# A change to a kernel

A Trainium2 kernel in raw Bass. Each change is traced through the code before it is run; then its result is given, and at the end why.

## The inputs

From the reference program:

~~~python
kernel_name = 'mk_xattn_seq_d4_seqx_r8_8b941d'
~~~

The reference program's inputs, by name, type and shape:

~~~text
x: float32 [8, 256, 256]
ctx_1024: float32 [8, 1601, 128]
pos_1xS: int32 [1, 256]
mask_BxS_ik0: int32 [8, 256]
mask_BxS2_bk0: bool [8, 1601]
L0_xattn_ln_in_w: float32 [256]
L0_xattn_ln_post_attn_w: float32 [256]
L0_xattn_ln_post_cross_w: float32 [256]
L0_xattn_v_qkv: float32 [256, 768]
L0_xattn_l_qkv: float32 [256, 768]
L0_xattn_v_dense: float32 [256, 256]
L0_xattn_l_dense: float32 [256, 256]
L0_xattn_cq_w: float32 [256, 128]
L0_xattn_ckv_w: float32 [128, 256]
L0_xattn_cdense_w: float32 [128, 256]
L0_xattn_v_gate: float32 [256, 688]
L0_xattn_v_up: float32 [256, 688]
L0_xattn_v_down: float32 [688, 256]
L0_xattn_l_gate: float32 [256, 688]
L0_xattn_l_up: float32 [256, 688]
L0_xattn_l_down: float32 [688, 256]
L1_xattn_ln_q_g: float32 [256]
L1_xattn_ln_q_b: float32 [256]
L1_xattn_Wq: float32 [256, 1024]
L1_xattn_Wkv: float32 [128, 2048]
L1_xattn_Wo: float32 [1024, 256]
L1_xattn_attn_gate: float32 [1]
L1_xattn_ln_ff_g: float32 [256]
L1_xattn_ln_ff_b: float32 [256]
L1_xattn_W1: float32 [256, 1024]
L1_xattn_W2: float32 [1024, 256]
L1_xattn_ff_gate: float32 [1]
L2_xattn_W_mem: float32 [256, 128]
L2_xattn_W_gate: float32 [256, 512]
L2_xattn_b_gate: float32 [256]
L2_xattn_norm_w: float32 [256]
L3_xattn_W_mem: float32 [256, 128]
L3_xattn_W_gate: float32 [256, 512]
L3_xattn_b_gate: float32 [256]
L3_xattn_norm_w: float32 [256]
~~~

## The kernel

This version passes the check below. Parts that the changes do not touch are left out, as marked.

~~~python
import numpy as np
import concourse.bass as bass
from concourse import mybir
from contextlib import ExitStack
F32, F32R, BF16 = mybir.dt.float32, mybir.dt.float32r, mybir.dt.bfloat16
I32, U8 = mybir.dt.int32, mybir.dt.uint8
ACT, ALU, AX = mybir.ActivationFunctionType, mybir.AluOpType, mybir.AxisListType
P = 128
B, S, D = 8, 256, 256
DC = D // P
C = 128
NK = 1601
KT = -(-NK // P)
KLAST = NK - (KT - 1) * P
NKP = NK + NK % 2
MW = -(-NKP // 4)
NC = 4
KCH = [(i * (NKP // 8 * 2), NKP // 8 * 2 if i < NC - 1 else NKP - i * (NKP // 8 * 2)) for i in range(NC)]
# ... lines 19 to 22 left out
NP = NH // 2
# ... lines 24 to 35 left out
    def sem(self, name):
        self.sems.append(self.nc.alloc_semaphore(f"{self.name}_{name}"))
        return self.sems[-1]
    def sems2(self, name):
        return [self.sem(f"{name}{k}") for k in range(2)]
    def sb(self, name, shape, dt=F32):
        return self.stack.enter_context(self.nc.sbuf_tensor(f"{self.name}_{name}", shape, dt, side=self.side))
# ... lines 43 to 61 left out
        self.eng, self.sem, self.n = eng, sem, before
# ... lines 63 to 144 left out
        self.src = src
# ... lines 146 to 330 left out
    def batch(b, p, last=False):
# ... lines 332 to 354 left out
def self_attention(nc, c, ph, early, ahead_, out_d):
    with ph:
# ... lines 357 to 365 left out
        max_ready, maxed, negmax_ready, diag_ready = (ph.sem(n) for n in ("max_ready", "maxed", "negmax_ready", "diag_ready"))
# ... lines 367 to 372 left out
        with nc.Block() as block:
# ... lines 374 to 465 left out
            def _(pe):
                prime(pe, max_ready, s0_ready, s1_ready, av_ready, sum_ready)
                def maxima(u, jj):
# ... lines 469 to 479 left out
                    for i in range(2):
                        o = max_ps[i][:].rearrange("p (t s) -> p t s", t=2)[:, :, 0:P]
                        nc.tensor.matmul(o, c["ident_b"][:], c["causal"][:, 0, 0:P].unsqueeze(1).to_broadcast([P, 2, P]),
                                         start=False, stop=True).then_inc(max_ready, 1)
# ... lines 484 to 541 left out
class MaskedContext:
    def __init__(self, nc, ph, src, c, masked_d):
        self.nc, self.src, self.c, self.masked_d = nc, src, c, masked_d
# ... lines 545 to 547 left out
        self.ct = ph.sb("ct", [P, 2, NKP])
# ... lines 549 to 560 left out
    def load(self, sp, b):
        if b >= 2:
            sp.wait_ge(self.read, b - 1)
        sp.dma_start(self.ct[:, b % 2, :], self.src["ctx_t"][b]).then_inc(self.loaded[b % 2], 16)
# ... lines 565 to 568 left out
    def scalar_step(self, act, b):
# ... lines 570 to 572 left out
        self.nc.scalar.activation(self.split[:, 0], self.out[:], ACT.Copy).then_inc(self.hi_ready, 1)
    def pool_step(self, pool, b):
        pool.wait_ge(self.hi_ready, b + 1)
        self.nc.gpsimd.tensor_tensor(self.split[:, 1], self.out[:], self.split[:, 0], ALU.subtract).then_inc(self.lo_ready, 1)
# ... lines 577 to 614 left out
        self.src, self.x_d, self.self_d = src, x_d, self_d
# ... lines 616 to 626 left out
def first_layer_output(nc, c, ph, early, ahead, x1_d, q_d):
    with ph:
# ... lines 629 to 638 left out
        pr_ready, high_ready, pr_copied = ph.sem("pr_ready"), ph.sem("high_ready"), ph.sem("pr_copied")
        def batch(j):
            return j if 0 <= j < B else None
        def wait(eng, sem, n):
            if n > 0:
                eng.wait_ge(sem, n)
        with nc.Block() as block:
            @block.sync
            def _(sp):
# ... lines 648 to 650 left out
                for j in range(-1, B + 1):
# ... lines 652 to 660 left out
                    if q is not None:
                        sp.wait_ge(pr_copied, 2 * q + 2)
                        sp.dma_start(q_d[q], pr[:, q % 2].bitcast(F32)).then_inc(q_stored[q % 2], 16)
# ... lines 664 to 672 left out
            def _(act):
# ... lines 674 to 684 left out
                def query_high(b, m):
                    act.wait_ge(pr_ready, 2 * b + m + 1)
                    wait(act, pr_copied, 2 * b + m - 1)
# ... lines 688 to 699 left out
            def _(dve):
                def split_experts(b):
# ... lines 702 to 707 left out
                    nc.vector.tensor_tensor(ae[:, b % 2, 1], at[:, b % 2], ae[:, b % 2, 0], ALU.subtract).then_inc(ae_ready, 1)
# ... lines 709 to 723 left out
                def query_low(b, m):
                    dve.wait_ge(high_ready, 2 * b + m + 1)
                    wait(dve, q_stored[b % 2], 16 * (b // 2))
                    nc.vector.scalar_tensor_tensor(pr[:, b % 2, 2 * m:2 * m + 2],
                                                   pr_ps[(2 * b + m) % 4][:].rearrange("p (m s) -> p m s", m=2), c["low"][:, 0:1],
                                                   high[:, m], ALU.mult, ALU.add).then_inc(pr_copied, 1)
# ... lines 730 to 743 left out
            def _(pe):
# ... lines 745 to 759 left out
                def project(b):
                    pe.wait_ge(xn_ready, b + 1)
                    for m in range(2):
                        wait(pe, pr_copied, 2 * b + m - 3)
# ... lines 764 to 779 left out
class Cross0Early:
    def __init__(self, ph, src, q_d):
        self.src, self.q_d = src, q_d
        self.ct, self.wk, self.wv = ph.sb("ct", [P, 2, NKP]), ph.sb("wk", [P, NG * P]), ph.sb("wv", [P, C])
# ... lines 784 to 789 left out
    def load_context(self, sp):
        sp.dma_start(self.ct[:, 0], self.src["ctx_t"][0]).then_inc(self.loaded[0], 16)
        sp.dma_start(self.wk[:], self.src["ck_stack"]).then_inc(self.w_ready, 16)
        sp.dma_start(self.wv[:], self.src["cv"]).then_inc(self.w_ready, 16)
    def queries(self, sp, b, g):
        for j in range(4):
            r = slice(32 * j, 32 * j + 32)
            sp.dma_start(self.qd[r, g, j % 2].bitcast(F32), self.q_d[b, r, g, :]).then_inc(self.q_loaded[g % 2], 16)
# ... lines 798 to 801 left out
    def context_chunk(self, nc, pool, c, b, p, i):
        keys, w = slice(KCH[i][0], KCH[i][0] + KCH[i][1]), KCH[i][1]
# ... lines 804 to 808 left out
    def fill(self, nc, pool, c):
# ... lines 810 to 818 left out
        nc.gpsimd.tensor_tensor(self.wk_lo[:], self.wk[:], self.wk_hi[:], ALU.subtract).then_inc(self.wl_ready, 1)
# ... lines 820 to 822 left out
def cross_attention_0(nc, src, c, ph, early, ahead_, out_d):
    with ph:
        ct, wk, wv, c_hi, c_lo, wk_hi, wk_lo = early.ct, early.wk, early.wv, early.c_hi, early.c_lo, early.wk_hi, early.wk_lo
# ... lines 826 to 838 left out
        max_ready, maxed, negmax_ready, diag_ready, shift_ready, shifted = (
            ph.sem(n) for n in ("max_ready", "maxed", "negmax_ready", "diag_ready", "shift_ready", "shifted"))
        s_ready, probs_ready, probs_used, av_copied, sum_ready, rsum_ready, out_ready = (
            ph.sem(n) for n in ("s_ready", "probs_ready", "probs_used", "av_copied", "sum_ready", "rsum_ready", "out_ready"))
        NM = 4 * NC
# ... lines 844 to 849 left out
        K_SET, V_SET, SHIFT_SET, SUM_SET = (1, 1), (0, 1), 1, 1
# ... lines 851 to 860 left out
        with nc.Block() as block:
            @block.sync
            def _(sp):
                prime(sp, *stored)
                def load(b, p):
                    counted(sp, probs_used, (b - 1) * NG * KT)
                    sp.dma_start(ct[:, p], src["ctx_t"][b]).then_inc(loaded[p], 16)
# ... lines 868 to 923 left out
            def _(act):
# ... lines 925 to 948 left out
                def exponentials(of_tile, r):
                    (b, p, g, n), t = of_tile
                    w = width(t)
                    act.wait_ge(s_ready, (n * KT + t) * 2 + r + 1 + PRIME)
                    if r == 0:
                        act.wait_ge(probs_used, n * KT + t - 3 + PRIME)
# ... lines 955 to 1006 left out
            def _(dve):
# ... lines 1008 to 1014 left out
                def maxima(u, q):
# ... lines 1016 to 1019 left out
                    dve.wait_ge(max_ready, n * NM + q + 1 + PRIME)
# ... lines 1021 to 1024 left out
                def negative_maxima(u, j):
                    b, p, g, n = u
                    dve.wait_ge(maxed, n * NM + 8 * j + 8 + PRIME)
# ... lines 1028 to 1035 left out
                def copy_av(u):
                    b, p, g, n = u
                    dve.wait_ge(probs_used, (n + 1) * KT + PRIME)
# ... lines 1039 to 1078 left out
            def _(pe):
                prime(pe, kp_ready, vp_ready, max_ready, shift_ready, s_ready, probs_used, sum_ready)
                pe.wait_ge(w_ready, 32)
                def k_chunk(u, i, h):
# ... lines 1083 to 1087 left out
                    o, cols, keys = m_ps[K_SET[i]][:, h * 512:h * 512 + w], slice(g * P, (g + 1) * P), slice(k0, k0 + w)
                    nc.tensor.matmul(o, wk_hi[:, cols], c_hi[:, p, keys], start=True, stop=False)
                    nc.tensor.matmul(o, wk_hi[:, cols], c_lo[:, p, keys], start=False, stop=False)
                    nc.tensor.matmul(o, wk_lo[:, cols], c_hi[:, p, keys], start=False, stop=True).then_inc(kp_ready, 1)
# ... lines 1092 to 1098 left out
                def maxima(u, q):
# ... lines 1100 to 1108 left out
                    last.then_inc(max_ready, 1)
# ... lines 1110 to 1116 left out
                def scores(of_tile):
# ... lines 1118 to 1121 left out
                    for r in range(2):
                        k = g * KT * 2 + 2 * t + r
                        pe.wait_ge(probs_ready, b * NG * KT * 2 + (k - 2 if k > 2 else (-1, 0, 0)[k]) + PRIME)
                        nc.tensor.matmul(s_ps[bank(of_tile, r)][0:w], ks[ROWS[r], g, t * P:t * P + w], qd[ROWS[r], g],
                                         start=True, stop=True).then_inc(s_ready, 1)
                def values(of_tile):
# ... lines 1128 to 1136 left out
                    last.then_inc(probs_used, 1)
                def max_item(nxt, after, q):
# ... lines 1139 to 1145 left out
                    else:
                        pe.wait_ge(maxed, n * NM + FREED[q] + PRIME)
                    maxima(nxt, q)
                def max_after_item(nxt, after, q):
                    if q < 2:
                        pe.wait_ge(maxed, nxt[3] * NM + 15 + q + PRIME)
                    elif q == 4:
                        pe.wait_ge(shifted, nxt[3] + 1 + PRIME)
                    else:
                        pe.wait_ge(maxed, after[3] * NM + FREED[q] + PRIME)
# ... lines 1156 to 1164 left out
                def ahead(u):
# ... lines 1166 to 1181 left out
                    pe.wait_ge(maxed, NM + PRIME)
                    shift(u)
                    for q in range(7):
                        if q == 1:
                            pe.wait_ge(shifted, 1 + PRIME)
                        elif q:
                            pe.wait_ge(maxed, NM + FREED_AHEAD[q] + PRIME)
# ... lines 1189 to 1192 left out
                def step(u, nxt):
                    b, p, g, n = u
                    after = nxt and following(nxt, NG)
                    for t in range(1, KT + 1):
# ... lines 1197 to 1205 left out
                        if nxt and t == shift_at:
                            pe.wait_ge(maxed, (after[3] * NM + 2 if after else nxt[3] * NM + 16) + PRIME)
# ... lines 1208 to 1216 left out
                        if nxt and nxt[2] == 0 and t == v_at:
                            pe.wait_ge(maxed, nxt[3] * NM + 11 + PRIME)
# ... lines 1219 to 1224 left out
                    if after:
                        pe.wait_ge(maxed, after[3] * NM + 5 + PRIME)
# ... lines 1227 to 1235 left out
class Cross1Early:
    def __init__(self, ph, src, q_d):
        self.src, self.q_d = src, q_d
# ... lines 1239 to 1242 left out
    def queries(self, sp, b, g):
        sp.dma_start(self.qp[:, g % 2], self.q_d[b, :, g, :]).then_inc(self.q_loaded[g % 2], 16)
def cross_attention_1(nc, c, ph, early, ahead_, masked_d, out_d):
    with ph:
# ... lines 1247 to 1250 left out
        q_hi, q_lo, shf = (ph.sb(n, [P, 2, S], F32R) for n in ("q_hi", "q_lo", "shf"))
# ... lines 1252 to 1265 left out
        max_ready, maxed, negmax_ready, diag_ready, shift_ready, shifted = (
            ph.sem(n) for n in ("max_ready", "maxed", "negmax_ready", "diag_ready", "shift_ready", "shifted"))
        s_ready, probs_ready, probs_used, added, av_copied, sum_ready, rsum_ready, out_ready = (
            ph.sem(n) for n in ("s_ready", "probs_ready", "probs_used", "added", "av_copied", "sum_ready", "rsum_ready", "out_ready"))
        NM = 4 * NC
        EARLY = 2 * PRIME
        ROWS = (slice(0, 64), slice(64, P))
        SETS = [range(t, min(t + 2, KT)) for t in range(0, KT, 2)]
        NS = len(SETS)
        K_BANK, V_BANK, SHIFT_BANK, SUM_BANK = (2, 1, 0, 2), (0, 2, 0, 1), 1, 1
# ... lines 1276 to 1293 left out
        with nc.Block() as block:
            @block.sync
            def _(sp):
# ... lines 1297 to 1305 left out
                def ahead(u):
                    for i, (k0, width_) in enumerate(KCH):
                        keys = slice(k0, k0 + width_)
# ... lines 1309 to 1329 left out
            def _(pool):
                prime(pool, added, added, q_ready, out_ready)
                def queries_low(u):
                    b, p, g, n = u
                    pool.wait_ge(qh_ready, n + 1 + PRIME)
                    nc.gpsimd.tensor_tensor(q_lo[:, g % 2], qp[:, g % 2], q_hi[:, g % 2], ALU.subtract).then_inc(q_ready, 1)
# ... lines 1336 to 1368 left out
            def _(act):
# ... lines 1370 to 1372 left out
                for part in range(2):
                    cols = slice(part * NP * P, (part + 1) * NP * P)
                    nc.scalar.activation(w_hi[:, cols], w[:, cols], ACT.Copy).then_inc(w_hi_ready, 1)
                def k_high(u, i):
# ... lines 1377 to 1380 left out
                    nc.scalar.activation(k_hi[:, g % 2, k0:k0 + w], r_ps[K_BANK[i]][:, 0:w], ACT.Copy).then_inc(kh_ready, 1)
                def v_tile(hb, t, ps):
# ... lines 1383 to 1388 left out
                    nc.scalar.activation(v[0:w, h, t], ps[0:w], ACT.Copy).then_inc(v_ready, 1)
                def exponential(u, t):
# ... lines 1391 to 1394 left out
                    act.wait_ge(s_ready, n * NS + s + 1 + PRIME)
                    act.wait_ge(probs_used, number - NPB + 1 + EARLY)
# ... lines 1397 to 1400 left out
                def copy_av(u):
                    b, p, g, n = u
                    act.wait_ge(probs_used, (n + 1) * KT + EARLY)
                    act.wait_ge(out_ready, n + PRIME)
                    nc.scalar.activation(av[:], av_ps[:, 0:S], ACT.Copy).then_inc(av_copied, 1)
# ... lines 1406 to 1453 left out
            def _(dve):
                prime(dve, k_ready, qh_ready, maxed, negmax_ready, diag_ready, shifted)
                for part in range(2):
                    cols = slice(part * NP * P, (part + 1) * NP * P)
                    dve.wait_ge(w_hi_ready, part + 1)
                    nc.vector.tensor_tensor(w_lo[:, cols], w[:, cols], w_hi[:, cols], ALU.subtract).then_inc(w_lo_ready, 1)
# ... lines 1460 to 1468 left out
                def k_low(u, i):
# ... lines 1470 to 1472 left out
                    nc.vector.tensor_tensor(k_lo[:, g % 2, k0:k0 + w], r_ps[K_BANK[i]][:, 0:w],
                                            k_hi[:, g % 2, k0:k0 + w], ALU.subtract).then_inc(k_ready, 1)
                def maxima(u, q):
# ... lines 1476 to 1480 left out
                    dve.wait_ge(max_ready, n * NM + q + 1 + PRIME)
                    nc.vector.tensor_reduce(partmax[:, m, i:i + 1], r_ps[MAX_BANK[q]][:, 0:KCH[i][1]], AX.X, ALU.max
                                            ).then_inc(maxed, 1)
                def diagonals(u):
                    b, p, g, n = u
                    dve.wait_ge(maxed, (n + 1) * NM + PRIME)
# ... lines 1487 to 1531 left out
            def _(pe):
                prime(pe, kp_ready, vp_ready, max_ready, shift_ready, s_ready, probs_used, probs_used, sum_ready)
                def k_chunk(u, i):
# ... lines 1535 to 1542 left out
                    o, cols, keys = r_ps[K_BANK[i]][:, 0:w], slice(g * P, g * P + P), slice(k0, k0 + w)
                    nc.tensor.matmul(o, w_hi[:, cols], c_hi[:, p, keys], start=True, stop=False)
                    nc.tensor.matmul(o, w_hi[:, cols], c_lo[:, p, keys], start=False, stop=False)
                    nc.tensor.matmul(o, w_lo[:, cols], c_hi[:, p, keys], start=False, stop=True).then_inc(kp_ready, 1)
                def v_tile(hb, t, ps):
# ... lines 1548 to 1551 left out
                    o, cols, keys = ps[0:w], slice(NP * P + h * 512, NP * P + h * 512 + 512), slice(t * P, t * P + w)
                    nc.tensor.matmul(o, c_hi[:, p, keys], w_hi[:, cols], start=True, stop=False)
                    nc.tensor.matmul(o, c_hi[:, p, keys], w_lo[:, cols], start=False, stop=False)
                    nc.tensor.matmul(o, c_lo[:, p, keys], w_hi[:, cols], start=False, stop=True).then_inc(vp_ready, 1)
                def maxima(u, q):
# ... lines 1557 to 1563 left out
                    nc.tensor.matmul(r_ps[MAX_BANK[q]][:, 0:w], q_hi[ROWS[h], g % 2, t * P:(t + 1) * P],
                                     k_hi[ROWS[h], g % 2, k0:k0 + w], start=True, stop=True).then_inc(max_ready, 1)
# ... lines 1566 to 1572 left out
                def scores(u, s):
# ... lines 1574 to 1580 left out
                    for t in SETS[s]:
                        w, keys = width(t), slice(t * P, t * P + width(t))
# ... lines 1583 to 1591 left out
                    last.then_inc(s_ready, 1)
                def values(u, s):
                    b, p, g, n = u
                    for t in SETS[s]:
# ... lines 1596 to 1604 left out
                        last.then_inc(probs_used, 1)
# ... lines 1606 to 1612 left out
                def ahead(u):
# ... lines 1614 to 1630 left out
                    pe.wait_ge(maxed, NM + PRIME)
# ... lines 1632 to 1640 left out
                def max_pair(u, nxt, j, before):
                    n = nxt[3]
                    for q in (2 * j, 2 * j + 1):
# ... lines 1644 to 1653 left out
                        else:
                            pe.wait_ge(maxed, n * NM + MAX_FREED[q] + PRIME)
# ... lines 1656 to 1662 left out
                def value_item(u, nxt, hb, t, j):
                    if j < 2:
                        pe.wait_ge(maxed, nxt[3] * NM + (6, 15)[j] + PRIME)
# ... lines 1666 to 1670 left out
                def key_item(u, after, i):
                    n = after[3] - 1
                    if i < 3:
                        pe.wait_ge(maxed, n * NM + (10, 14, 16)[i] + PRIME)
# ... lines 1675 to 1677 left out
                def slot(u, nxt, s, before):
# ... lines 1679 to 1700 left out
                    if s == 0 and before:
                        if nxt:
                            pe.wait_ge(maxed, nxt[3] * NM + 2 + PRIME)
# ... lines 1704 to 1717 left out
        self.src, self.cross_d, self.x1_d = src, cross_d, x1_d
# ... lines 1719 to 1727 left out
def first_layer_tail(nc, src, c, ph, early, ahead_, masked_d, x3_d, q_d):
# ... lines 1729 to 1731 left out
    with ph:
# ... lines 1733 to 1744 left out
        VAR_C, VAR_A = slice(0, S), slice(S, 2 * S)
# ... lines 1746 to 1754 left out
        xs_ready, xq_ready, pr_ready, pr_copied = (ph.sem(n) for n in ("xs_ready", "xq_ready", "pr_ready", "pr_copied"))
# ... lines 1756 to 1758 left out
        def wait(eng, sem, n):
            if n > 0:
                eng.wait_ge(sem, n)
        with nc.Block() as block:
            @block.sync
            def _(sp):
# ... lines 1765 to 1772 left out
                for j in range(B + 2):
# ... lines 1774 to 1783 left out
                    if batch(j - 2) is not None:
# ... lines 1785 to 1788 left out
                        sp.wait_ge(pr_copied, (j - 1) * KP)
                        sp.dma_start(q_d[j - 2], pr[:]).then_inc(q_stored, 16)
# ... lines 1791 to 1813 left out
            def _(act):
# ... lines 1815 to 1831 left out
                def copy_query(b, m):
                    act.wait_ge(pr_ready, b * KP + m + 1)
                    wait(act, q_stored, 16 * b)
                    nc.scalar.activation(pr[:, 2 * m:2 * m + 2], pr_ps[m % 2][:].rearrange("p (m s) -> p m s", m=2), ACT.Copy
                                         ).then_inc(pr_copied, 1)
                inverse_a(0)
                for j in range(B + 2):
                    h, n, q1, q2 = batch(j), batch(j + 1), batch(j - 1), batch(j - 2)
# ... lines 1840 to 1844 left out
                    if q2 is not None:
                        for m in range(2):
                            copy_query(q2, m)
# ... lines 1848 to 1851 left out
                    if q2 is not None:
                        for m in range(2, KP):
                            copy_query(q2, m)
            @block.vector
            def _(dve):
# ... lines 1857 to 1862 left out
                def experts(b):
# ... lines 1864 to 1875 left out
                    nc.vector.tensor_tensor(xe[:, b % 2, 1], xn[:], xe[:, b % 2, 0], ALU.subtract).then_inc(xe_ready, 1)
# ... lines 1877 to 1887 left out
                def centre(b):
                    dve.wait_ge(mean_ready, b + 1)
                    dve.wait_ge(x3_ready, b + 1)
                    nc.vector.tensor_tensor(xc[:], x3[:, b % 2], stat_ps[:, VAR_C].unsqueeze(1).to_broadcast([P, DC, S]), ALU.subtract
# ... lines 1892 to 1924 left out
            def _(pe):
# ... lines 1926 to 1974 left out
                def project(b, m):
# ... lines 1976 to 1979 left out
                    wait(pe, pr_copied, b * KP + m - 1)
# ... lines 1981 to 1988 left out
                for j in range(B + 2):
                    h, n, q1, q2 = batch(j), batch(j + 1), batch(j - 1), batch(j - 2)
# ... lines 1991 to 2001 left out
                    if q2 is not None:
                        for m in range(KP):
                            project(q2, m)
# ... lines 2005 to 2008 left out
        self.ph, self.src, self.attn_d, self.x3_d = ph, src, attn_d, x3_d
# ... lines 2010 to 2020 left out
def second_layer_tail(nc, src, c, ph, early, ahead_, x5_d, q_d):
    KH = FF1 // P
    NH_ = KH // 2
    with ph:
        early.second_buffers()
        wa, at, x3 = early.wa, early.at, early.x3
        w1, w2, wp = ph.sb("w1", [P, DC, FF1]), ph.sb("w2", [P, KH, D]), ph.sb("wp", [P, DC, C])
# ... lines 2028 to 2030 left out
        hid, x5, pr = ph.sb("hid", [P, KH, S]), ph.sb("x5", [P, 2, DC, S]), ph.sb("pr", [P, 2, S])
# ... lines 2032 to 2039 left out
        in_ready, hid_ready, down_ready, x5_ready, pr_ready, pr_copied = (
            ph.sem(n) for n in ("in_ready", "hid_ready", "down_ready", "x5_ready", "pr_ready", "pr_copied"))
        def batch(j):
            return j if 0 <= j < B else None
        def wait(eng, sem, n):
            if n > 0:
                eng.wait_ge(sem, n)
        with nc.Block() as block:
            @block.sync
            def _(sp):
# ... lines 2050 to 2061 left out
                for j in range(B + 1):
                    if batch(j + 3) is not None:
                        load(j + 3)
                    if batch(j) is not None:
                        sp.wait_ge(x5_ready, j + 1)
                        sp.dma_start(x5_d[j], x5[:, j % 2]).then_inc(x_stored[j % 2], 16)
                    if batch(j - 1) is not None:
                        sp.wait_ge(pr_copied, j)
                        sp.dma_start(q_d[j - 1], pr[:, (j - 1) % 2]).then_inc(q_stored[(j - 1) % 2], 16)
# ... lines 2071 to 2085 left out
            def _(act):
# ... lines 2087 to 2099 left out
                def copy_query(b):
                    act.wait_ge(pr_ready, b + 1)
                    wait(act, q_stored[b % 2], b // 2 * 16)
                    nc.scalar.activation(pr[:, b % 2], pr_ps[:, 0:S], ACT.Copy).then_inc(pr_copied, 1)
# ... lines 2104 to 2113 left out
            def _(dve):
# ... lines 2115 to 2119 left out
                def centre(b):
# ... lines 2121 to 2123 left out
                    nc.vector.tensor_tensor(xc[:], x4[:, b % 3], stat_ps[:, 0:S].unsqueeze(1).to_broadcast([P, DC, S]), ALU.subtract
# ... lines 2125 to 2136 left out
                def output(b):
# ... lines 2138 to 2140 left out
                    nc.vector.scalar_tensor_tensor(x5[:, b % 2], out_ps[:].rearrange("p (m s) -> p m s", m=DC), c["tanh_gate"][:, 1:2],
# ... lines 2142 to 2155 left out
            def _(pe):
# ... lines 2157 to 2200 left out
                def project(b):
# ... lines 2202 to 2204 left out
                    wait(pe, pr_copied, b)
                    for k in range(DC):
                        last = nc.tensor.matmul(pr_ps[:, 0:S], wp[:, k], x5[:, b % 2, k], start=(k == 0), stop=(k == DC - 1))
# ... lines 2208 to 2224 left out
                        attend(n2)
                    if q is not None:
                        project(q)
                    if h is not None:
                        down(h)
# ... lines 2230 to 2238 stand in the diff
    def first_weights(self, sp):
        for k, layer in enumerate(("L2", "L3")):
            sp.dma_start(self.wm[:, k], self.src[layer + "_mem_t"]).then_inc(self.w_ready, 16)
            sp.dma_start(self.wg[:, k], self.src[layer + "_gate"]).then_inc(self.w_ready, 16)
        sp.dma_start(self.wp[:], self.src["L3_mem"]).then_inc(self.w_ready, 16)
    def context(self, sp, b):
        self.keys(sp, b)
        self.values(sp, b)
    def items(self, sp, b):
# ... lines 2248 to 2256 stand in the diff
        sp.dma_start(self.x5[:, b % 4], self.x_d[b]).then_inc(self.values_loaded[b % 4], 16)
    def round_first(self, nc, pool, c):
        one = c["ones"][:, 0:1]
        pool.wait_ge(self.keys_loaded[0], 32)
        nc.gpsimd.tensor_tensor(self.q2_r[:, 0], self.q2[:, 0], one.to_broadcast([P, S]), ALU.mult).then_inc(self.q_rounded, 1)
        pool.wait_ge(self.q_rounded, 1)
        nc.gpsimd.tensor_tensor(self.ct_r[:, 0], self.ct[:, 0], one.to_broadcast([P, NKP]), ALU.mult).then_inc(self.rounded, 1)
def memory_layers(nc, src, c, ph, early, out_d):
    ORDER = [(2, b) for b in range(4)] + [(3, b) for b in range(4)] + [(2, b) for b in range(4, B)] + [(3, b) for b in range(4, B)]
    NI = len(ORDER)
    AT = {item: j for j, item in enumerate(ORDER)}
    SLOTS = [range(t, min(t + 2, KT)) for t in range(0, KT, 2)]
    NS = len(SLOTS)
    NM = 2 * NC
    with ph:
# ... lines 2272 to 2278 stand in the diff
        probs, acc = ph.sb("probs", [P, 4, 2, S]), ph.sb("acc", [P, 2, 2, S])
        av, ln_sum, rsum = (ph.sb(n, [P, S]) for n in ("av", "ln_sum", "rsum"))
        mem, mc = ph.sb("mem", [P, 2, S]), ph.sb("mc", [P, 2, DC, S])
        e, e1, g, gm = (ph.sb(n, [P, DC, S]) for n in ("e", "e1", "g", "gm"))
        f, sq = ph.sb("f", [P, 2, DC, S]), ph.sb("sq", [P, DC, S])
        ln_var, rs, out = ph.sb("ln_var", [P, S]), ph.sb("rs", [P, S]), ph.sb("out", [P, 2, DC, S])
        s_ps, max_ps, av_ps = ph.banks("s", 3), ph.banks("max", 2), ph.banks("av", 1)[0]
        g0_ps, g1_ps = ph.banks("g0", 1)[0], ph.banks("g1", 1)[0]
        b_ready, stored = ph.sem("b_ready"), ph.sems2("stored")
        max_ready, maxed, negmax_ready, diag_ready = (
            ph.sem(n) for n in ("max_ready", "maxed", "negmax_ready", "diag_ready"))
        s_ready, probs_ready, probs_used, added, av_copied = (
            ph.sem(n) for n in ("s_ready", "probs_ready", "probs_used", "added", "av_copied"))
        sum_ready, ln_ready, rsum_ready, mem_ready, mcp_ready, mc_ready, gp_ready, e_ready = (
            ph.sem(n) for n in ("sum_ready", "ln_ready", "rsum_ready", "mem_ready", "mcp_ready", "mc_ready", "gp_ready", "e_ready"))
        e1_ready, g_ready, gm_ready, f_ready, sq_ready, var_ready, lnv_ready, rs_ready, out_ready = (
# ... lines 2295 to 2300 stand in the diff
        def wait(eng, sem, n):
            if n > 0:
                eng.wait_ge(sem, n)
        def projected(j):
            return sum(1 for layer, b in ORDER[:max(j + 1, 0)] if layer == 2)
        def finished(j):
            return sum(1 for layer, b in ORDER[:max(j + 1, 0)] if layer == 3)
        with nc.Block() as block:
# ... lines 2309 to 2316 stand in the diff
                    if b >= 4:
                        wait(sp, f_ready, AT[2, b - 4] + 1)
                    early.values(sp, b)
                    early.stream(sp, b)
                def store(b):
                    n = finished(AT[3, b]) - 1
                    sp.wait_ge(out_ready, AT[3, b] + 1)
                    sp.dma_start(out_d[b], out[:, n % 2]).then_inc(stored[n % 2], 16)
                for b in range(2, B):
                    load_keys(b)
                    load_values(b)
# ... lines 2328 to 2332 left out
            def _(pool):
                def add(j, s):
                    n, w = j * NS + s, width(SLOTS[s][-1])
# ... lines 2336 to 2339 left out
                    else:
                        pool.wait_ge(added, j * (NS - 1) + s - 1)
# ... lines 2342 to 2348 left out
                def fuse(j):
                    layer, b = ORDER[j]
                    x = x5 if layer == 2 else x6
                    pool.wait_ge(g_ready, j + 1)
                    pool.wait_ge(mc_ready, j + 1)
                    nc.gpsimd.tensor_tensor(gm[:], g[:], mc[:, j % 2], ALU.mult).then_inc(gm_ready, 1)
                    pool.wait_ge(gm_ready, j + 1)
                    wait(pool, out_ready, j - 1)
                    pool.wait_ge(values_loaded[b % 4], 32 * (b // 4 + 1))
                    nc.gpsimd.tensor_tensor(f[:, j % 2], gm[:], x[:, b % 4], ALU.add).then_inc(f_ready, 1)
# ... lines 2359 to 2364 stand in the diff
                        add(a, 1)
                    if h1 is not None:
                        context(h1)
                    if a is not None:
                        add(a, 2)
                        add(a, 3)
                    if h2 is not None:
                        fuse(h2)
                    if a is not None:
                        for s in range(4, NS):
                            add(a, s)
            @block.scalar
            def _(act):
                act.preload_act_table_set(EXP_LN)
                act.wait_ge(b_ready, 2)
                def round_keys(j):
# ... lines 2381 to 2390 stand in the diff
                    wait(act, probs_used, n - 3)
                    if s >= 4:
                        act.wait_ge(added, j * (NS - 1) + max(s - 4, 1))
                    elif j:
                        act.wait_ge(added, (j - 1) * (NS - 1) + s + 3)
                    nc.scalar.activation(probs[0:w, n % 4, 0:m], s_ps[n % 3][0:w, 0:m * S].rearrange("p (t s) -> p t s", t=m),
                                         ACT.Exp, scale=D ** -0.5).then_inc(probs_ready, 1)
                def copy_av(j):
                    act.wait_ge(probs_used, (j + 1) * NS)
                    wait(act, mem_ready, j)
                    nc.scalar.activation(av[:], av_ps[:, 0:S], ACT.Copy).then_inc(av_copied, 1)
                def inverse_sum(j):
                    act.wait_ge(sum_ready, j + 1)
                    nc.scalar.activation(ln_sum[:], g1_ps[:, 0:S], ACT.Ln).then_inc(ln_ready, 1)
# ... lines 2405 to 2413 left out
                def copy_context(j):
# ... lines 2415 to 2417 left out
                    nc.scalar.activation(mc[:, j % 2], g0_ps[:].rearrange("p (m s) -> p m s", m=DC), ACT.Copy).then_inc(mc_ready, 1)
                def gate(j):
                    act.wait_ge(gp_ready, j + 1)
                    wait(act, e1_ready, j)
                    for m in range(DC):
                        last = nc.scalar.activation(e[:, m], g1_ps[:, m * S:(m + 1) * S], ACT.Exp, scale=-1.0,
                                                    bias=neg_b[:, ORDER[j][0] - 2, m:m + 1])
                    last.then_inc(e_ready, 1)
                def copy_query(j):
                    b = ORDER[j][1]
# ... lines 2428 to 2435 stand in the diff
                        copy_av(h1)
                    if a is not None:
                        exponential(a, 0)
                    if h3 is not None:
                        inverse_root(h3)
# ... lines 2441 to 2444 left out
                    if n is not None and ORDER[n][0] == 2:
# ... lines 2446 to 2451 left out
                    if h3 is not None and ORDER[h3][0] == 2:
                        copy_query(h3)
# ... lines 2454 to 2461 left out
            def _(dve):
                for k in range(2):
                    nc.vector.tensor_scalar(neg_b[:, k], c[layers[k] + "_bgate"][:], -1.0, None, ALU.mult).then_inc(b_ready, 1)
                def maxima(j, m):
                    if m == 0:
                        wait(dve, negmax_ready, j)
                    dve.wait_ge(max_ready, j * NM + m + 1)
                    nc.vector.tensor_reduce(partmax[:, m // NC, m % NC:m % NC + 1], max_ps[m % 2][:, 0:KCH[m % NC][1]], AX.X, ALU.max
                                            ).then_inc(maxed, 1)
                def diagonals(j):
                    dve.wait_ge(maxed, (j + 1) * NM)
# ... lines 2473 to 2475 left out
                    wait(dve, s_ready, (j - 1) * NS)
# ... lines 2477 to 2480 left out
                def result(j):
                    layer, b = ORDER[j]
                    dve.wait_ge(rs_ready, j + 1)
                    dve.wait_ge(f_ready, j + 1)
                    if layer == 2:
                        if b >= 4:
                            wait(dve, f_ready, AT[3, b - 4] + 1)
                        o = x6[:, b % 4]
                    else:
                        n = finished(j) - 1
                        wait(dve, stored[n % 2], n // 2 * 16)
                        o = out[:, n % 2]
                    for k in range(DC):
# ... lines 2494 to 2499 stand in the diff
                    nc.vector.tensor_scalar(e1[:], e[:], BIG, 1.0, ALU.min, ALU.add).then_inc(e1_ready, 1)
                    dve.wait_ge(e1_ready, j + 1)
                    wait(dve, gm_ready, j)
                    nc.vector.reciprocal(g[:], e1[:]).then_inc(g_ready, 1)
                for m in range(NM):
                    maxima(0, m)
                diagonals(0)
                for j in range(NI + 3):
                    n, h2, h3 = item(j + 1), item(j - 2), item(j - 3)
                    if h3 is not None:
# ... lines 2510 to 2519 stand in the diff
                    layer, b = ORDER[j]
                    k0, w = KCH[m % NC]
                    if m == 0:
                        pe.wait_ge(rounded, projected(j))
                        if layer == 3:
                            pe.wait_ge(pr_copied, projected(AT[2, b]))
                    wait(pe, maxed, j * NM + m - 1)
                    q_r = q2_r[:, j % 2] if layer == 2 else q3_r[:, b % 4]
                    nc.tensor.matmul(max_ps[m % 2][:, 0:w], q_r[:, m // NC * P:(m // NC + 1) * P], ct_r[:, b % 4, k0:k0 + w],
# ... lines 2529 to 2544 stand in the diff
                    b = ORDER[j][1]
                    n = j * NS + s
                    pe.wait_ge(probs_ready, n + 1)
                    if s == 0:
                        pe.wait_ge(values_loaded[b % 4], 32 * (b // 4 + 1))
                        wait(pe, av_copied, j)
                    for k, t in enumerate(SLOTS[s]):
                        w = width(t)
                        last = nc.tensor.matmul(av_ps[:, 0:S], cn[0:w, b % 4, t], probs[0:w, n % 4, k], start=(t == 0), stop=(t == KT - 1))
                    last.then_inc(probs_used, 1)
                def sums(j):
                    pe.wait_ge(added, (j + 1) * (NS - 1))
                    wait(pe, e_ready, j)
                    for k in range(2):
                        last = nc.tensor.matmul(g1_ps[:, 0:S], c["ones"][:], acc[:, j % 2, k], start=(k == 0), stop=(k == 1))
                    last.then_inc(sum_ready, 1)
                def context(j):
                    k = ORDER[j][0] - 2
# ... lines 2563 to 2568 left out
                def gate(j, m):
                    layer, b = ORDER[j]
                    x = x5 if layer == 2 else x6
                    if m == 0:
                        pe.wait_ge(ln_ready, j + 1)
                        wait(pe, pr_copied, projected(j - 2))
                        pe.wait_ge(mc_ready, j + 1)
                        if layer == 3:
                            pe.wait_ge(out_ready, AT[2, b] + 1)
                        else:
                            pe.wait_ge(values_loaded[b % 4], 32 * (b // 4 + 1))
                    for k in range(2 * DC):
                        rhs = x[:, b % 4, k] if k < DC else mc[:, j % 2, k - DC]
                        last = nc.tensor.matmul(g1_ps[:, m * S:(m + 1) * S], wg[:, layer - 2, k, m * P:(m + 1) * P], rhs,
# ... lines 2583 to 2591 left out
                def project(j):
                    b = ORDER[j][1]
                    pe.wait_ge(out_ready, j + 1)
                    pe.wait_ge(ln_ready, min(j + 3, NI))
                    for k in range(DC):
                        last = nc.tensor.matmul(g1_ps[:, 0:S], wp[:, k], x6[:, b % 4, k], start=(k == 0), stop=(k == DC - 1))
                    last.then_inc(pr_ready, 1)
                for m in range(NM):
# ... lines 2600 to 2602 left out
                for j in range(NI + 3):
                    a, n, h1, h2, h3 = item(j), item(j + 1), item(j - 1), item(j - 2), item(j - 3)
# ... lines 2605 to 2615 left out
                    if h3 is not None and ORDER[h3][0] == 2:
                        project(h3)
# ... lines 2618 to 2656 left out
def build(nc, src, out):
    def scratch(name, shape, dt=F32):
        return nc.dram_tensor("d_" + name, shape, dt, kind="Internal").ap()
    with ExitStack() as ctx:
# ... lines 2661 to 2679 left out
        masked_d = scratch("masked_ctx", [B, P, 2, NKP])
# ... lines 2681 to 2706 left out
        x5_d = scratch("x5", [B, P, DC, S])
        q2_d = scratch("q2", [B, P, S])
# ... lines 2709 to 2715 left out
def _inputs(inputs):
# ... lines 2717 to 2724 left out
    a = {
        "x_t": x.reshape(B, S, DC, P).transpose(0, 3, 2, 1),
        "ctx_t": np.concatenate([ctx, ctx[:, NK - 1:NK]], axis=1)[:, :NKP].transpose(0, 2, 1),
        "ctx_n": np.concatenate([ctx, np.zeros((B, KT * P - NK, C), f32)], axis=1).reshape(B, KT, P, C).transpose(0, 2, 1, 3),
# ... lines 2729 to 2743 left out
    a["ck_stack"] = stacked(n["L0_xattn_ckv_w"][:, :C])
    a["cv"] = n["L0_xattn_ckv_w"][:, C:]
# ... lines 2746 to 2756 left out
    for layer in ("L2", "L3"):
        a[layer + "_mem"] = rows(n[layer + "_xattn_W_mem"])
        a[layer + "_mem_t"] = n[layer + "_xattn_W_mem"].T
        a[layer + "_gate"] = rows(n[layer + "_xattn_W_gate"].T)
        a[layer + "_bgate"], a[layer + "_norm"] = cols(n[layer + "_xattn_b_gate"]), cols(n[layer + "_xattn_norm_w"])
# ... lines 2762 to 2802 left out
    src = {k: nc.dram_tensor("in_" + k, v.shape, mybir.dt.from_np(v.dtype), kind="ExternalInput").ap()
           for k, v in arrays.items()}
# ... lines 2805 to 2808 left out
~~~

## The check

Each version is built for the chip and then run in the instruction-level simulator with its race detector on. The run must end, and the outputs must be finite and agree with the reference within bounds. A version can fail by a data race, a semaphore race, a deadlock, NaN or inf, wrong values, a read of memory that it has not written, or a refusal by the build. The simulator fills memory that was never written with NaN and refuses most reads of bytes that still belong to an earlier tile. The race detector takes semaphore waits and drains, with what follows from them, as order. Queue order serves between TensorE's matmuls and transposes, except in the row-tile case below; on another engine it does not order a compute instruction's write after an earlier compute instruction's read, whatever the distance. It also counts as data races, when nothing orders them, two engines on one PSUM bank and 32-partition quadrant, reads included; two matmuls from different row tiles of one tiling mode into one bank and quadrant; and two Pool instructions in which different Q7 cores both read or both write the same 16 partitions, the cores being counted from each operand's start partition. A wait on an engine's compute instruction covers its earlier compute instructions. Most reads of SBUF or PSUM bytes last written under another tensor's name are refused, padding included.

## Change 1, to the kernel above

~~~diff
--- before.py
+++ after.py
@@ -2230,9 +2230,9 @@
 class MemoryEarly:
     def __init__(self, ph, src, q_d, x_d):
         self.src, self.q_d, self.x_d = src, q_d, x_d
-        self.ct, self.cn = ph.sb("ct", [P, 4, NKP]), ph.sb("cn", [P, 4, KT, C])
+        self.ct, self.cn = ph.sb("ct", [P, 2, NKP]), ph.sb("cn", [P, 4, KT, C])
         self.ct_r = ph.sb("ct_r", [P, 4, NKP], F32R)
-        self.q2, self.q2_r, self.x5 = ph.sb("q2", [P, 4, S]), ph.sb("q2_r", [P, 2, S], F32R), ph.sb("x5", [P, 4, DC, S])
+        self.q2, self.q2_r, self.x5 = ph.sb("q2", [P, 2, S]), ph.sb("q2_r", [P, 2, S], F32R), ph.sb("x5", [P, 4, DC, S])
         self.wm, self.wg, self.wp = ph.sb("wm", [P, 2, D]), ph.sb("wg", [P, 2, 2 * DC, D]), ph.sb("wp", [P, DC, C])
         self.keys_loaded, self.values_loaded = ([ph.sem(f"{n}{k}") for k in range(4)] for n in ("keys_loaded", "values_loaded"))
         self.w_ready, self.rounded, self.q_rounded = ph.sem("w_ready"), ph.sem("rounded"), ph.sem("q_rounded")
@@ -2248,9 +2248,9 @@
         self.queries(sp, b)
         self.stream(sp, b)
     def keys(self, sp, b):
-        sp.dma_start(self.ct[:, b % 4], self.src["ctx_t"][b]).then_inc(self.keys_loaded[b % 4], 16)
+        sp.dma_start(self.ct[:, b % 2], self.src["ctx_t"][b]).then_inc(self.keys_loaded[b % 4], 16)
     def queries(self, sp, b):
-        sp.dma_start(self.q2[:, b % 4], self.q_d[b]).then_inc(self.keys_loaded[b % 4], 16)
+        sp.dma_start(self.q2[:, b % 2], self.q_d[b]).then_inc(self.keys_loaded[b % 4], 16)
     def values(self, sp, b):
         sp.dma_start(self.cn[:, b % 4], self.src["ctx_n"][b]).then_inc(self.values_loaded[b % 4], 16)
     def stream(self, sp, b):
@@ -2272,7 +2272,8 @@
         ct, cn, ct_r, q2, q2_r, x5 = early.ct, early.cn, early.ct_r, early.q2, early.q2_r, early.x5
         wm, wg, wp, w_ready, rounded = early.wm, early.wg, early.wp, early.w_ready, early.rounded
         keys_loaded, values_loaded = early.keys_loaded, early.values_loaded
-        q3, q3_r = ph.sb("q3", [P, 4, S]), ph.sb("q3_r", [P, 4, S], F32R)
+        ct_lo, q2_lo = ph.sb("ct_lo", [P, 4, NKP], F32R), ph.sb("q2_lo", [P, 2, S], F32R)
+        q3, q3_lo, q3_r = ph.sb("q3", [P, S]), ph.sb("q3_lo", [P, 4, S], F32R), ph.sb("q3_r", [P, 4, S], F32R)
         x6, neg_b = ph.sb("x6", [P, 4, DC, S]), ph.sb("neg_b", [P, 2, DC])
         partmax, negmax = ph.sb("partmax", [P, 2, NC]), ph.sb("negmax", [P, 2])
         diag = ph.sb("diag", [P, 2, S], F32R)
@@ -2295,6 +2296,7 @@
             ph.sem(n) for n in ("e1_ready", "g_ready", "gm_ready", "f_ready", "sq_ready", "var_ready", "lnv_ready", "rs_ready",
                                 "out_ready"))
         pr_ready, pr_copied = ph.sem("pr_ready"), ph.sem("pr_copied")
+        rests_ready, q3_ready = ph.sem("rests_ready"), ph.sem("q3_ready")
         layers = ("L2", "L3")
         def item(j):
             return j if 0 <= j < NI else None
@@ -2309,8 +2311,7 @@
             @block.sync
             def _(sp):
                 def load_keys(b):
-                    if b >= 4:
-                        wait(sp, probs_used, (AT[3, b - 4] + 1) * NS)
+                    sp.wait_ge(rests_ready, b - 1)
                     early.keys(sp, b)
                     early.queries(sp, b)
                 def load_values(b):
@@ -2359,6 +2360,9 @@
                     pool.wait_ge(f_ready, j + 1)
                     wait(pool, var_ready, j)
                     nc.gpsimd.tensor_tensor(sq[:], f[:, j % 2], f[:, j % 2], ALU.mult).then_inc(sq_ready, 1)
+                pool.wait_ge(rounded, 1)
+                nc.gpsimd.tensor_tensor(q2_lo[:, 0], q2[:, 0], q2_r[:, 0], ALU.subtract)
+                nc.gpsimd.tensor_tensor(ct_lo[:, 0], ct[:, 0], ct_r[:, 0], ALU.subtract).then_inc(rests_ready, 1)
                 for j in range(NI + 3):
                     a, h1, h2 = item(j), item(j - 1), item(j - 2)
                     if a is not None:
@@ -2381,10 +2385,10 @@
                     layer, b = ORDER[j]
                     act.wait_ge(keys_loaded[b % 4], 32 * (b // 4 + 1))
                     if b >= 4:
-                        wait(act, max_ready, (AT[3, b - 4] + 1) * NM)
-                    wait(act, max_ready, (j - 1) * NM)
-                    nc.scalar.activation(q2_r[:, j % 2], q2[:, b % 4], ACT.Copy)
-                    nc.scalar.activation(ct_r[:, b % 4], ct[:, b % 4], ACT.Copy).then_inc(rounded, 1)
+                        wait(act, s_ready, (AT[3, b - 4] + 1) * NS)
+                    wait(act, s_ready, (j - 1) * NS)
+                    nc.scalar.activation(q2_r[:, j % 2], q2[:, b % 2], ACT.Copy)
+                    nc.scalar.activation(ct_r[:, b % 4], ct[:, b % 2], ACT.Copy).then_inc(rounded, 1)
                 def exponential(j, s):
                     n, m, w = j * NS + s, len(SLOTS[s]), width(SLOTS[s][-1])
                     act.wait_ge(s_ready, n + 1)
@@ -2428,8 +2432,9 @@
                     act.wait_ge(pr_ready, projected(j))
                     if b >= 4:
                         wait(act, s_ready, (AT[3, b - 4] + 1) * NS)
+                    wait(act, q3_ready, projected(j) - 1)
                     nc.scalar.activation(q3_r[:, b % 4], g1_ps[:, 0:S], ACT.Copy)
-                    nc.scalar.activation(q3[:, b % 4], g1_ps[:, 0:S], ACT.Copy).then_inc(pr_copied, 1)
+                    nc.scalar.activation(q3[:], g1_ps[:, 0:S], ACT.Copy).then_inc(pr_copied, 1)
                 for j in range(NI + 3):
                     a, n, h1, h3 = item(j), item(j + 1), item(j - 1), item(j - 3)
                     if h1 is not None:
@@ -2494,6 +2499,15 @@
                         last = nc.vector.scalar_tensor_tensor(o[:, k], f[:, j % 2, k], c[layers[layer - 2] + "_norm"][:, k:k + 1],
                                                               rs[:], ALU.mult, ALU.mult)
                     last.then_inc(out_ready, 1)
+                def split_query(j):
+                    b = ORDER[j][1]
+                    dve.wait_ge(pr_copied, projected(j))
+                    nc.vector.tensor_tensor(q3_lo[:, b % 4], q3[:], q3_r[:, b % 4], ALU.subtract).then_inc(q3_ready, 1)
+                def split_keys(j):
+                    b = ORDER[j][1]
+                    dve.wait_ge(rounded, projected(j))
+                    nc.vector.tensor_tensor(q2_lo[:, j % 2], q2[:, b % 2], q2_r[:, j % 2], ALU.subtract)
+                    nc.vector.tensor_tensor(ct_lo[:, b % 4], ct[:, b % 2], ct_r[:, b % 4], ALU.subtract).then_inc(rests_ready, 1)
                 def sigmoid(j):
                     dve.wait_ge(e_ready, j + 1)
                     wait(dve, g_ready, j)
@@ -2510,10 +2524,16 @@
                         result(h3)
                     if h2 is not None:
                         sigmoid(h2)
+                    if n is not None and ORDER[n][0] == 2:
+                        split_keys(n)
                     if n is not None:
                         for m in range(NM):
                             maxima(n, m)
+                            if m == 1 and h3 is not None and ORDER[h3][0] == 2:
+                                split_query(h3)
                         diagonals(n)
+                    elif h3 is not None and ORDER[h3][0] == 2:
+                        split_query(h3)
             @block.tensor
             def _(pe):
                 def maxima(j, m):
@@ -2529,16 +2549,21 @@
                                      start=True, stop=True).then_inc(max_ready, 1)
                 def scores(j, s):
                     layer, b = ORDER[j]
-                    q = q2[:, b % 4] if layer == 2 else q3[:, b % 4]
+                    q_r, q_lo = (q2_r[:, j % 2], q2_lo[:, j % 2]) if layer == 2 else (q3_r[:, b % 4], q3_lo[:, b % 4])
                     n = j * NS + s
                     wait(pe, probs_ready, n - 2)
                     if s == 0:
-                        pe.wait_ge(keys_loaded[b % 4], 32 * (b // 4 + 1))
+                        pe.wait_ge(rests_ready, projected(j))
+                        if layer == 3:
+                            pe.wait_ge(q3_ready, projected(AT[2, b]))
                         pe.wait_ge(diag_ready, j + 1)
                     for k, t in enumerate(SLOTS[s]):
                         w = width(t)
                         o = s_ps[n % 3][0:w, k * S:(k + 1) * S]
-                        nc.tensor.matmul(o, ct[:, b % 4, t * P:t * P + w], q, start=True, stop=False)
+                        keys = slice(t * P, t * P + w)
+                        nc.tensor.matmul(o, ct_r[:, b % 4, keys], q_r, start=True, stop=False)
+                        nc.tensor.matmul(o, ct_r[:, b % 4, keys], q_lo, start=False, stop=False)
+                        nc.tensor.matmul(o, ct_lo[:, b % 4, keys], q_r, start=False, stop=False)
                         last = nc.tensor.matmul(o, c["ones_r"][:, 0:w], diag[:, j % 2], start=False, stop=True)
                     last.then_inc(s_ready, 1)
                 def values(j, s):
~~~

### Trace

1. Hunks in order.
- MemoryEarly: `ct` goes from 4 slots to 2, and `q2` from 4 to 2.
- `keys`/`queries`: the slot becomes `b % 2`; the semaphore stays `keys_loaded[b % 4]`.
- memory_layers: adds `ct_lo` (4 slots), `q2_lo` (2) and `q3_lo` (4); `q3` becomes one slot.
- Semaphores: adds `rests_ready` and `q3_ready`.
- `load_keys`: the `probs_used` wait at `b >= 4` is removed and `rests_ready >= b - 1` takes its place.
- Pool prologue: two subtractions and one `rests_ready` increment.
- `round_keys`: its waits move from `max_ready` to `s_ready`.
- `copy_query`: waits on `q3_ready` and writes a single `q3`.
- DVE: adds `split_query` and `split_keys`.
- PE `scores`: three F32R products replace one fp32 product.

2. Numbers. KT = 13, NS = 7, NM = 8, NI = 16. AT[2,0..3] = 0..3, AT[3,0..3] = 4..7, AT[2,4..7] = 8..11, AT[3,4..7] = 12..15. `projected` is 1, 2, 3, 4 for items 0..3, stays 4 through item 7, and is 5 at item 8.

3. Space. The early tensors come to 88,624 bytes per partition: ct 12,816, cn 26,624, ct_r 25,632, q2 and q2_r 4,096, x5 8,192, weights 11,264. The phase tensors come to about 89,176, `ct_lo` being 25,632 of that. The sum is near 177,800 against about 212,992 usable, before the constants. The constants' sizes are left out, but roughly 35 KB remains for them.

4. Is the two-slot `ct` overwritten too soon? `load_keys(2)` waits `rests_ready >= 1`, the Pool subtraction of batch 0, which follows Pool's rounding of batch 0. `load_keys(4)` waits for 3: `split_keys(2)` is done, and that waited `rounded >= 3`, so ACT's read of `ct[:, 0]` for batch 2 is over. `load_keys(7)` waits for 6, so batch 5 is split. PE no longer reads `ct` or `q2` in `scores`. Both slots hold.

5. Can DVE's first `rests_ready` increment come before Pool's? `split_keys(1)` needs `rounded >= 2`, from `round_keys(1)`. Its call is in lines left out. The ACT loop opens straight after `copy_query`, and the only printed guard that fits, `if n is not None and ORDER[n][0] == 2`, stands after `exponential(a, 0)`. That one waits for `scores(0, 0)`, which waits `rests_ready >= 1`. With the call there, only Pool can supply the first increment, and the chain then orders DVE behind it. No fault shows.

6. Are `q2_lo`, `ct_lo`, `ct_r` and `q2_r` reused safely? `round_keys(2)` waits `s_ready >= 7`, so all scores of item 0 have ended, and `split_keys(2)` follows `rounded >= 3`. `round_keys(8)`, batch 4, waits max(35, 49), which covers item 4's reads of slot 0. `scores` itself waits `rests_ready`, so DVE's reads of `ct_r` are also behind `s_ready`. These orders are complete.

7. The single `q3`. `copy_query(0)` runs at j = 3, and `split_query(0)` on DVE after `maxima(4, 1)`, with `pr_copied >= 1`. `copy_query(1)` waits `q3_ready >= 1`. That is already required by `scores(4, 0)`, which `exponential(4, 0)` awaited earlier in that trip. For h3 = 8..11, n = 12..15, so the `elif` arm is never taken. `scores(12, 0)` waits `q3_ready >= 5`, given by `split_query(8)` at j = 11. No cycle appears.

8. Operands. The Pool and DVE subtractions use SBUF only and write F32R tensors; all start at partition 0, so each Q7 core keeps to its own partitions. The four matmuls of a group have start True, then False three times, on one output region, and their operands are F32R throughout. Two tiles k = 0, 1 in one bank are separate groups one after the other; a later start clears bits only, and the first group is complete by then. Legal.

9. What else did the removed wait protect? It was `wait(sp, probs_used, (AT[3, b - 4] + 1) * NS)`. SP runs `load_keys(b)` and then `load_values(b)`, so that wait also stood before `early.values`, which writes `self.cn[:, b % 4]`. The body of `load_values` is fully visible: the diff ends at its `def`, and the next lines are `if b >= 4:`, `wait(sp, f_ready, AT[2, b - 4] + 1)`, `early.values(sp, b)` and `early.stream(sp, b)`. Its own wait concerns only `x5`.

10. Run b = 4. Before the change SP needed `probs_used >= 35`, meaning all `values` of item 4, layer 3 batch 0, had ended. Now it needs `rests_ready >= 3`, given by DVE in its trip j = 1, and `f_ready >= 1`, given by `fuse(0)` in Pool's trip j = 2. Then a DMA writes `cn[:, 0]` with batch 4.

11. Who still reads batch 0 from `cn[:, 0]`? `values(4, s)` on PE reads `cn[0:w, b % 4, t]` with b = 0, since item 4 is (3, 0). It waits `values_loaded[0] >= 32`, long met by the first load, plus `probs_ready >= 29` and up. Nothing in those waits holds the DMA back, and nothing printed on SP ahead of load 4 waits for item 4. The DMA can be issued about two items before the reads, so the write is unordered with them and probably lands first.

12. Could the left-out SP lines 2328 to 2331 order it? They may hold stores. A store placed in the loop after `load_values(b)` would have to stand at b = 2 or 3 to help load 4; `store(0)`, for one, waits `out_ready >= 5`. Nothing printed suggests that, and the original explicit wait at b = 4 would have been idle if it were so. Those lines are not seen; on the printed ones, load 4 is unprotected.

13. Consequences beyond the race. Item 4 would weight batch 4's context by batch 0's probabilities, giving finite but wrong values. The second load also raises `values_loaded[0]` towards 64 while item 4's waits ask only for 32, which had been reached already. `x5` keeps its `f_ready` guard.

14. Weighing. The new split operands and semaphores trace clean. The loss of the `probs_used` wait leaves the DMA into `cn[:, 0]` unordered with PE's reads in `values(4, s)`, on every schedule as far as ordering goes. The race detector should report it before outputs are compared, so the forecast is a data race in SBUF on `cn`, with wrong values behind it.

Verdict before the run: it fails with a data race (chance of passing: 4 in 100).

### Result

The version failed with a data race.

~~~text
RaceCondition: Single-core race (core 0)
READ(mem_cn) without proper synchronization with prior op WRITE(mem_cn) that updates mem_values_loaded0 to 48, but this READ only waited on mem_values_loaded0 >= 32 since its last clear or decrement (1712 increments before that are not counted). The prior op is SDMA packets on HWDGE queue of SP (qSPDynamicHW) engines 0,1,2,3,4,5,6,7,8,9,10,11,12,13,14,15 (#864 on engine 0).
Prior Instruction I-35831 :  SP DMACopy wait:S[mem_f_ready]>=1 out=[dt.float32@mem_cn_set:[[6656, 128], [1, 1664]]] in=[dt.float32@in_ctx_n_set+851968:[[1664, 128], [1, 1664]]] queue=qSPDynamicHW mode=Copy oob_is_err=True cce_op=AluOpType.bypass single_packet=False ant_dge_precooked=True  update:S[mem_values_loaded0]+=16
Current Instruction I-38316 :  PE Matmult wait:S[mem_av_copied]>=4 out=[dt.float32@mem_av0_set:[[512, 128], [1, 256]]] in=[dt.float32@mem_probs_set:[[2048, 128], [1, 256]], dt.float32@mem_cn_set:[[6656, 128], [1, 128]]] start_tensor_calc=True stop_tensor_calc=False tile_size=(128, 128) tile_position=(0, 0) 
~~~

## Trying a fix

Steps 9 to 11 found this fault: the write is the batch 4 load of `cn[:, 0]`, released by `mem_f_ready` >= 1 and raising `mem_values_loaded0` to 48; the read, waiting for 32, is in `values(4, s)`. `load_values` must regain `probs_used` >= 35, leaving `load_keys` early.

~~~diff
--- before.py
+++ after.py
@@ -2317,4 +2317,5 @@
                 def load_values(b):
                     if b >= 4:
+                        wait(sp, probs_used, (AT[3, b - 4] + 1) * NS)
                         wait(sp, f_ready, AT[2, b - 4] + 1)
                     early.values(sp, b)
~~~

The last `values` matmul of item `(3, b - 4)` raises `probs_used` to the awaited count, so every PE read of that `cn` slot precedes its reload. SP already stood at these counts before the change, and item 4 needs no batch 4 data, so no new cycle shows. What remains is a fault hidden behind the first: left-out PE lines might place late `maxima` before `project`, while DVE waits in `split_query`. That is the main risk. Chance of passing: 85 in 100.

The patched version passed the check.

The pass confirms that the restored `probs_used` wait orders the `cn` reload behind its last reader, and the feared stall between `maxima` and `project` did not occur; the patched version was not run on a chip. The printed lines already excluded that stall: each item during which DVE runs `split_query` is of layer 3, and PE's `maxima` waits at `m == 0` for the `pr_copied` count that follows from that `project`, so a `project` placed after any of these `maxima` would have stopped the kernel before the change too. It cures the fault. On SP the wait in `load_values(b)` also holds back `early.stream` and the next `load_keys`, so from batch 4 on only batch 4's key loads have no such wait ahead of them.

## Why change 1 failed

Two engines, or an engine and a DMA, that touch the same SBUF bytes need an order between them from semaphore waits or drains, or from what follows from these, when at least one of them writes, whichever access the program means to come first. The check states this rule, and the Trainium skill's architecture overview says that engines run in parallel and synchronise only through semaphores, so a chip is exposed too. Before the change, SP's program order carried the wait in `load_keys` over to the value load that follows it.

The trace in hindsight. The forecast was right. Step 9 decided it, by asking what else the removed wait protected, and steps 10 and 11 recount correctly. The space sum of step 3 and the counts of steps 6 and 7 also hold. Step 3 left the constants open, step 5 guessed where `round_keys` is called, and step 12 rested on unseen SP lines. The race shows that those SP lines do not order load 4, and the pass of the patched version settles the space and deadlock doubts for this check. The wrong values of step 13 were not shown, since the race ended the run.

To carry over. When a change removes a wait because its buffer has a new guard, list every later instruction on that queue which the wait also held back, and check that each is still ordered, by its own wait or by a chain of waits, after the earlier accesses of its bytes that it must follow.
